# A change to a kernel

A Trainium2 kernel in Tile for eight cores. Each change is traced through the code before it is run; then its result is given, and at the end why.

## The inputs

From the reference program:

~~~python
kernel_name = 'mk_sandwich_d1_jaxref_r4_a9d572'
~~~

The reference program's inputs, by name, type and shape, before any split over the cores:

~~~text
L0_attn_x: bfloat16 [4, 512, 512]
L0_attn_W_xproj: bfloat16 [96, 512]
L0_attn_W_dt: bfloat16 [512, 64]
L0_attn_b_dt: bfloat16 [512]
L0_attn_A_log: bfloat16 [512, 16]
L0_attn_D_param: bfloat16 [512]
L0_ffn_router_w: bfloat16 [32, 512]
L0_ffn_e_bias: bfloat16 [32]
L0_ffn_W_gate: bfloat16 [32, 512, 256]
L0_ffn_W_up: bfloat16 [32, 512, 256]
L0_ffn_W_down: bfloat16 [32, 256, 512]
L0_ffn_shared_gate: bfloat16 [512, 512]
L0_ffn_shared_up: bfloat16 [512, 512]
L0_ffn_shared_down: bfloat16 [512, 512]
~~~

## The kernel

This version passes the check below. Lines that stand in the diff are not repeated here, as marked.

~~~python
import contextlib
import ml_dtypes
import numpy as np
from concourse import bass, mybir
from concourse.replica_groups import (
    PhysicalAddress,
    get_dma_mask_from_physical,
    logical_to_physical_core_id,
)
BF = mybir.dt.bfloat16
F32 = mybir.dt.float32
OP = mybir.AluOpType
AF = mybir.ActivationFunctionType
AX = mybir.AxisListType
ALL = ("core_a", "core_b", "hbm")
GROUPS = [list(range(8))]
CAP = 80
def input_shard_spec():
    return {
        "L0_attn_x": (("core_a", "core_b"), None, None),
        "L0_attn_W_dt": ("hbm", None),
        "L0_attn_b_dt": ("hbm",),
        "L0_attn_A_log": ("hbm", None),
        "L0_ffn_W_gate": (ALL, None, None),
        "L0_ffn_W_up": (ALL, None, None),
        "L0_ffn_W_down": (ALL, None, None),
    }
def rank_phys(arm, r):
    return logical_to_physical_core_id(arm.logical - arm.logical % 8 + r, arm.node_id_4)
def peer(arm, r):
    ph = rank_phys(arm, r)
    pa = PhysicalAddress.from_phys(ph, node_id=arm.node_id_4)
    return dict(
        pid=pa.pnc,
        routing_id=pa.rid,
        dma_engine_mask=get_dma_mask_from_physical(arm.pa.phys, ph),
    )
def engines_of(arm, src, dst):
    return bin(get_dma_mask_from_physical(rank_phys(arm, src), rank_phys(arm, dst))).count("1")
def const_bf():
    c = np.zeros((128, 704), np.float32)
    i = np.arange(128)
    c[:, 0:128] = np.eye(128)
    c[:, 128:256] = i[:, None] < i[None, :]
    c[:, 256:384] = 1.0
    c[:, 384:704] = np.repeat(np.arange(80), 4)[None, :]
    return c.astype(ml_dtypes.bfloat16)
def const_f32():
    c = np.zeros((128, 34 + 64 + 512), np.float32)
    c[:, 0] = np.arange(128)
    c[:, 1] = 1e-5
    c[:, 2:34] = -(np.arange(32) + 1) * 1e-30
    c[:, 34:98] = np.arange(64) % 16 != 0
    c[:, 98:610] = np.arange(512) % 16 != 0
    return c
def kernel(tc, ins, outs):
    nc = tc.nc
    POOL = mybir.EngineType.Pool
    x = ins["L0_attn_x"]
    out = outs[0][:].rearrange("b t d -> (b t) d")
    pid_v = nc.vector.partition_id()
    half_v = pid_v % 2
    tile_v = (pid_v // 2) * 4 + half_v
    with contextlib.ExitStack() as st:
        cp = st.enter_context(tc.sbuf_pool(name="const", bufs=1))
        wk = st.enter_context(tc.sbuf_pool(name="work", bufs=2))
        pp = st.enter_context(tc.psum_pool(name="ps", bufs=1))
        dp = st.enter_context(tc.tile_pool(name="dr", bufs=1, space=bass.MemoryType.DRAM))
        est = contextlib.ExitStack()
        ep = est.enter_context(tc.sbuf_pool(name="early", bufs=1))
        def ps(shape, dt=F32, name="g"):
# ... lines 72 to 78 stand in the diff
        cb = cp.tile([128, 704], BF, name="cb")
        cf = cp.tile([128, 610], F32, name="cf")
        wxp = ep.tile([96, 512], BF, name="wxp")
        wdt = ep.tile([128, 2, 64], BF, name="wdt")
        wdtT = ep.tile([65, 256], BF, name="wdtT")
        alog = ep.tile([128, 2, 16], BF, name="alog")
# ... lines 85 to 103 stand in the diff
        def weight_prep():
            pt = ps([128, 4, 96], BF)
            for k in range(4):
                nc.tensor.transpose(pt[:, k, :], wxp[:, k * 128 : (k + 1) * 128], ident[0:96, 0:96])
            nc.vector.tensor_copy(wxpT[:], pt[:])
            pt = ps([64, 2, 128], BF)
            for b in range(2):
                nc.tensor.transpose(pt[:, b, :], wdt[:, b, :], ident)
            nc.vector.tensor_copy(wdtT[0:64, :], pt[:].rearrange("p b d -> p (b d)"))
            nc.scalar.activation(aneg[:], alog[:], AF.Exp)
            nc.gpsimd.tensor_scalar(aneg[:], aneg[:], -1.0, None, OP.mult)
        wxpT = ep.tile([128, 4, 96], BF, name="wxpT")
        aneg = ep.tile([128, 2, 16], F32, name="aneg")
        mv = cp.tile([128, 4, 2], F32, name="mv")
        rs0 = cp.tile([128, 4], F32, name="rs0")
        ln0 = cp.tile([128, 4], F32, name="ln0")
        nm0 = cp.tile([128, 4], F32, name="nm0")
        xn = ep.tile([128, 4, 512], BF, name="xn")
        BC = [ep.tile([128, 2, 16, 256], BF, name=f"BC{s}") for s in range(2)]
# ... lines 123 to 128 stand in the diff
                nc.vector.bn_stats(bs[:], xs[:, t, :])
                nc.vector.bn_aggr(mv[:, t, :], bs[:])
            tt = slice(2 * s, 2 * s + 2)
            rstd_of(rs0[:, tt], mv[:, tt, 1], ln0[:, tt])
            nc.vector.scalar_tensor_tensor(nm0[:, tt], mv[:, tt, 0], -1.0, rs0[:, tt], OP.mult, OP.mult)
            for t in (2 * s, 2 * s + 1):
                nc.vector.tensor_scalar(xn[:, t, :], xs[:, t, :], rs0[:, t : t + 1], nm0[:, t : t + 1], OP.mult, OP.add)
            xnT = ep.tile([128, 4, 256], BF, name=f"xnT{s}")
            for kk in range(2):
                pt = ps([128, 2, 256], BF)
                for k in range(2):
                    for t in range(2):
                        nc.tensor.transpose(pt[:, k, t * 128 : (t + 1) * 128], xn[:, 2 * s + t, (2 * kk + k) * 128 : (2 * kk + k + 1) * 128], ident)
                (nc.vector.tensor_copy if kk else nc.scalar.copy)(xnT[:, 2 * kk : 2 * kk + 2, :], pt[:])
            xd = ps([96, 256])
            for k in range(4):
                nc.tensor.matmul(xd[:], wxpT[:, k, :], xnT[:, k, :], start=(k == 0), stop=(k == 3))
            bcT = ep.tile([96, 256], BF, name=f"bcT{s}")
            nc.vector.tensor_copy(bcT[64:96, :], xd[64:96, :])
            draw = ep.tile([65, 256], BF, name=f"draw{s}")
            nc.gpsimd.memset(draw[64:65, :], 1.0)
# ... lines 150 to 157 stand in the diff
                    )
# ... lines 159 to 165 stand in the diff
            nc.vector.scalar_tensor_tensor(delta[s][:], z[:], 0.0, na[:], OP.max, OP.add)
            nc.vector.tensor_tensor(u[s][:], delta[s][:], xnT[:, bass.ds(half_v * 2, 2), :], OP.mult)
        weight_prep()
        pre(0)
        pre(1)
        SY.dma_start(out=dpar[:], in_=ins["L0_attn_D_param"][:].unsqueeze(0).to_broadcast([128, 512]))
        SY.dma_start(out=rw[:], in_=ins["L0_ffn_router_w"][:, :])
        SY.dma_start(out=ebias[:], in_=ins["L0_ffn_e_bias"][:].unsqueeze(0).to_broadcast([128, 32]))
        rwT = cp.tile([128, 4, 32], BF, name="rwT")
        pt = ps([128, 4, 32], BF)
        for k in range(4):
            nc.tensor.transpose(pt[:, k, :], rw[:, k * 128 : (k + 1) * 128], ident[0:32, 0:32])
        nc.scalar.copy(rwT[:], pt[:])
        xo = cp.tile([128, 2, 512], F32, name="xo")
        yD = cp.tile([128, 2, 512], F32, name="yD")
        rso = cp.tile([128, 2], F32, name="rso")
        nmo = cp.tile([128, 2], F32, name="nmo")
        for j in range(2):
            own = bass.ds(half_v + 2 * j, 1)
            nc.vector.tensor_copy(rso[:, j : j + 1], rs0[:, own])
            nc.vector.tensor_copy(nmo[:, j : j + 1], nm0[:, own])
            nc.vector.tensor_copy(xo[:, j, :].unsqueeze(1), xs[:, own, :])
            nc.scalar.activation(yD[:, j, :], xo[:, j, :], AF.Identity, bias=nmo[:, j : j + 1], scale=rso[:, j : j + 1])
            nc.gpsimd.tensor_tensor(yD[:, j, :], yD[:, j, :], dpar[:], OP.mult)
# ... lines 190 to 214 stand in the diff
                            nc.tensor.matmul(yps[:, t, b * 128 : (b + 1) * 128], hc[:, i, t * 128 : (t + 1) * 128], ident, start=False, stop=last, skip_group_check=True)
            return yps
# ... lines 217 to 223 stand in the diff
        lT = cp.tile([128, 4, 256], BF, name="lT")
        nm1 = cp.tile([128, 2], F32, name="nm1")
        pay = cp.tile([128, 2, 64], BF, name="pay")
        wgt = cp.tile([128, 2, 32], BF, name="wgt")
        def exchange(j, yps):
            ysb = cp.tile([128, 2, 256], BF, name=f"ysb{j}")
            nc.scalar.copy(ysb[:], yps[:])
            with tc.collective(replica_groups=GROUPS, shared_outs=[yc[j][:]], sems=1, alternate_barrier_sems=True, stream="e1") as cc:
                (sm,) = cc.sems
                for arm in tc.SwitchCoreId([POOL], n=256):
                    me = arm.logical % 8
                    hf = me % 2
# ... lines 236 to 242 stand in the diff
            rs1, rs2, nm2, lt = t1x("rs1"), t1x("rs2"), t1x("nm2"), t1x("lt")
            nc.vector.tensor_tensor(yD[:, j, :], yD[:, j, :], yc[j][:].rearrange("p a d -> p (a d)"), OP.add)
            bs = wk.tile([128, 6], F32, name="bs")
            nc.vector.bn_stats(bs[:], yD[:, j, :])
            nc.vector.bn_aggr(mv1[:], bs[:])
            rstd_of(rs1[:], mv1[:, 1:2], lt[:])
            nc.vector.scalar_tensor_tensor(r1[:, j, :], yD[:, j, :], rs1[:], xo[:, j, :], OP.mult, OP.add)
            bs = wk.tile([128, 6], F32, name="bs")
            nc.vector.bn_stats(bs[:], r1[:, j, :])
# ... lines 252 to 258 stand in the diff
            nc.vector.scalar_tensor_tensor(nm1[:, j : j + 1], mv1[:, 0:1], -1.0, rs1[:], OP.mult, OP.mult)
            with tc.collective(replica_groups=GROUPS, shared_outs=[XA[j][:]], sems=1, stream="xa") as cc:
                (sm,) = cc.sems
                inc = cc.remote_dma_broadcast_einops(XA[j][:], x2h[:, j, :], remote_sem=sm, repeat="R p f -> S p R f")
                cc.wait_inc(sm, inc, acquire=[XA[j][:]])
            jt = slice(j * 128, (j + 1) * 128)
            for src, dst in ((x2h, hT), (x2l, lT)):
                pt = ps([128, 4, 128], BF)
                for k in range(4):
                    nc.tensor.transpose(pt[:, k, :], src[:, j, k * 128 : (k + 1) * 128], ident)
                nc.scalar.copy(dst[:, :, jt], pt[:])
            lg = ps([128, 32])
            for k in range(4):
                nc.tensor.matmul(lg[:], hT[:, k, jt], rwT[:, k, :], start=(k == 0), stop=False)
# ... lines 273 to 279 stand in the diff
            scg = sc[:].rearrange("p (g e) -> p g e", e=4)
            M = cp.tile([128, 8, 2], F32, name=f"M{j}")
            N = cp.tile([128, 8, 2], F32, name=f"N{j}")
            t1, t2, t3 = t1x("t1", 8), t1x("t2", 8), t1x("t3", 8)
            nc.vector.tensor_tensor(M[:], scg[:, :, 0:2], scg[:, :, 2:4], OP.max)
            nc.vector.tensor_tensor(N[:], scg[:, :, 0:2], scg[:, :, 2:4], OP.min)
            nc.vector.tensor_tensor(t1[:], M[:, :, 0], M[:, :, 1], OP.max)
            nc.vector.tensor_tensor(t2[:], M[:, :, 0], M[:, :, 1], OP.min)
            nc.vector.tensor_tensor(t3[:], N[:, :, 0], N[:, :, 1], OP.max)
            nc.vector.tensor_tensor(t2[:], t2[:], t3[:], OP.max)
            nc.vector.tensor_tensor(t1[:], t1[:], t2[:], OP.add)
            g8, e8, msk = t1x("g8", 8), t1x("e8", 8), t1x("msk", 32)
            mk, wun, wsum, big = t1x("mk", 32, BF), t1x("wun", 32), t1x("wsum"), t1x("big", 32)
            nc.vector.max(g8[:], t1[:])
            nc.vector.scalar_tensor_tensor(msk[:].rearrange("p (g e) -> p g e", e=4), t1[:].unsqueeze(2).to_broadcast([128, 8, 4]), g8[:, 2:3], scg, OP.is_ge, OP.mult)
            nc.vector.tensor_tensor(msk[:], msk[:], cf[:, 2:34], OP.add)
            nc.vector.max(e8[:], msk[:])
            nc.vector.tensor_scalar(mk[:], msk[:], e8[:, 3:4], None, OP.is_ge)
# ... lines 298 to 303 stand in the diff
            with tc.collective(replica_groups=GROUPS, shared_outs=[RA[j][:]], sems=1, stream="ra") as cc:
                (sm,) = cc.sems
                inc = cc.remote_dma_broadcast_einops(RA[j][:], pay[:, j, :], remote_sem=sm, repeat="R p f -> S p R f")
                cc.wait_inc(sm, inc, acquire=[RA[j][:]])
            nc.vector.scalar_tensor_tensor(wun[:], msk[:], e8[:, 3:4], sco[:], OP.is_ge, OP.mult, accum_out=wsum[:])
            nc.vector.tensor_scalar(wsum[:], wsum[:], 1e-20, None, OP.add)
            nc.vector.reciprocal(wsum[:], wsum[:])
            nc.vector.tensor_scalar(wgt[:, j, :], wun[:], wsum[:], 2.5, OP.mult, OP.mult)
        wg = cp.tile([128, 4, 4, 256], BF, name="wg")
        wu = cp.tile([128, 4, 4, 256], BF, name="wu")
        wd = cp.tile([128, 4, 2, 512], BF, name="wd")
        shT = [cp.tile([128, 4, 512], BF, name="sh" + nm) for nm in ("gate", "up", "down")]
        sgT, suT, sdT = shT
# ... lines 317 to 323 stand in the diff
                        for b in range(4):
                            nc.tensor.transpose(pt[:, b * 128 : (b + 1) * 128], raw[:, b, k * 128 : (k + 1) * 128], ident)
                        nc.scalar.copy(tr[:, k, :], pt[:])
                nc.sync.dma_start(out=wg[:], in_=ins["L0_ffn_W_gate"][:].rearrange("e (k p) i -> p e k i", p=128))
                nc.sync.dma_start(out=wu[:], in_=ins["L0_ffn_W_up"][:].rearrange("e (k p) i -> p e k i", p=128))
                nc.sync.dma_start(out=wd[:], in_=ins["L0_ffn_W_down"][:].rearrange("e (k p) d -> p e k d", p=128))
        yps0 = scan(0)
        exchange(0, yps0)
        front(0)
        yps1 = scan(1)
        load_ffn()
# ... lines 335 to 341 stand in the diff
            nc.vector.tensor_copy(totw[:, :, :, j, :], RA[j][:, :, bass.ds(pid_v * 4 + 32, 4)].rearrange("p (b h) e -> p e b h", h=2))
        totwf = totw[:].rearrange("p e b j h -> p (e b j h)")
        nc.vector.tensor_tensor_scan(pin[:].rearrange("p e t -> p (e t)"), cf[:, 34:98], totwf, 0.0, OP.mult, OP.add)
        nc.vector.tensor_tensor(pin[:].rearrange("p e t -> p (e t)"), pin[:].rearrange("p e t -> p (e t)"), totwf, OP.subtract)
        pg = cp.tile([128, 2, 4, 2, 4], BF, name="pg")
        S = lp.tile([128, 2, 8, CAP, 4], BF, name="S")
        pinv = pin[:].rearrange("p e (b j h) -> p j b h e", j=2, h=2)
        for j in range(2):
# ... lines 350 to 435 stand in the diff
            lt3 = cp.tile([128, 1], F32, name=f"lt3{j}")
            fin = cp.tile([128, 512], BF, name=f"fin{j}")
            bs = wk.tile([128, 6], F32, name="bs")
            nc.vector.bn_stats(bs[:], po[j][:])
            nc.vector.bn_aggr(mv3[:], bs[:])
# ... lines 441 to 461 stand in the diff
~~~

## The check

Each version is built for the chip and then run in the instruction-level simulator with its race detector on. The run must end, and the outputs must be finite and agree with the reference within bounds. A version can fail by a data race, a semaphore race, a deadlock, NaN or inf, wrong values, a read of memory that it has not written, or a refusal by the build. The simulator fills memory that was never written with NaN and refuses most reads of bytes that still belong to an earlier tile. Tile gives a tile its slot at its first write; tiles of one tag take their slots in the order in which the code first writes them, while other ready work may be reordered; a deadlock over slots is found when the kernel is built.

## Change 1, to the kernel above

~~~diff
--- before.py
+++ after.py
@@ -72,7 +72,8 @@
             return pp.tile(shape, dt, tag="g", bufs=6, name=name)
         def yb(shape, name):
             return pp.tile(shape, F32, tag="y", bufs=2, name=name)
-        nc.scalar.preload_act_table_set("natural_log_exp_and_others")
+        LNEXP, SILU = "natural_log_exp_and_others", "silu_and_others"
+        nc.scalar.preload_act_table_set(LNEXP)
         xs = ep.tile([128, 4, 512], BF, name="xs")
         cbt = nc.inline_tensor(const_bf(), name="cbt")
         cft = nc.inline_tensor(const_f32(), name="cft")
@@ -85,19 +86,21 @@
         dpar = ep.tile([128, 512], BF, name="dpar")
         rw = ep.tile([32, 512], BF, name="rw")
         ebias = cp.tile([128, 32], BF, name="ebias")
-        SY, AC = nc.sync, nc.scalar
+        SY = nc.sync
         SY.dma_start(out=xs[:, 0, :], in_=x[0, 0:128, :])
-        AC.dma_start(out=xs[:, 1, :], in_=x[0, 128:256, :])
-        SY.dma_start(out=cf[:], in_=cft[:])
-        AC.dma_start(out=cb[:], in_=cbt[:])
+        SY.dma_start(out=xs[:, 1, :], in_=x[0, 128:256, :])
         SY.dma_start(out=wxp[:], in_=ins["L0_attn_W_xproj"][:, :])
-        AC.dma_start(out=wdt[:], in_=ins["L0_attn_W_dt"][:].rearrange("(b p) r -> p b r", p=128))
+        SY.dma_start(out=cb[:], in_=cbt[:])
+        SY.dma_start(out=wdt[:], in_=ins["L0_attn_W_dt"][:].rearrange("(b p) r -> p b r", p=128))
+        SY.dma_start(out=wdtT[64:65, :], in_=ins["L0_attn_b_dt"][:].unsqueeze(0))
         SY.dma_start(out=alog[:], in_=ins["L0_attn_A_log"][:].rearrange("(b p) n -> p b n", p=128))
-        SY.dma_start(out=wdtT[64:65, :], in_=ins["L0_attn_b_dt"][:].unsqueeze(0))
         SY.dma_start(out=xs[:, 2, :], in_=x[0, 256:384, :])
         SY.dma_start(out=xs[:, 3, :], in_=x[0, 384:512, :])
+        SY.dma_start(out=cf[:], in_=cft[:])
+        epst = cp.tile([128, 1], F32, name="epst")
+        nc.vector.memset(epst[:], 1e-5)
         ident, tri, ones, iota = cb[:, 0:128], cb[:, 128:256], cb[:, 256:384], cb[:, 384:704]
-        slotp, eps = cf[:, 0:1], cf[:, 1:2]
+        slotp, eps = cf[:, 0:1], epst[:]
         def rstd_of(dst, var, tmp):
             nc.scalar.activation(tmp, var, AF.Ln, bias=eps)
             nc.scalar.activation(dst, tmp, AF.Exp, scale=-0.5)
@@ -123,6 +126,7 @@
         delta = [ep.tile([128, 2, 256], F32, name=f"delta{s}") for s in range(2)]
         u = [ep.tile([128, 2, 256], BF, name=f"u{s}") for s in range(2)]
         last_bc = [None]
+        Bfirst = []
         def pre(s):
             for t in (2 * s, 2 * s + 1):
                 bs = wk.tile([128, 6], F32, name="bs")
@@ -150,8 +154,15 @@
             nc.scalar.copy(draw[0:64, :], xd[0:64, :])
             bcd = dp.tile([32, 256], BF, name=f"bcd{s}")
             nc.sync.dma_start(out=bcd[:], in_=bcT[64:96, :])
-            for g in range(4):
-                for w in range(2):
+            if s == 0:
+                for hf in range(2):
+                    bp = ps([128, 2, 256])
+                    for i in range(2):
+                        n = 2 * hf + i
+                        nc.tensor.matmul(bp[:, i, :], ident[64:96, 64 + n : 65 + n].to_broadcast([32, 128]), bcT[64:96, :], start=True, stop=True)
+                    Bfirst.append(bp)
+            for g, w in (((1, 0), (0, 1), (2, 0), (1, 1), (3, 0), (2, 1), (3, 1), (0, 0)) if s == 0 else [(g, w) for g in range(4) for w in range(2)]):
+                if True:
                     last_bc[0] = nc.sync.dma_start(
                         out=BC[s][:, w, 4 * g : 4 * g + 4, :].rearrange("p n l -> p (n l)"),
                         in_=bcd[16 * w + 4 * g : 16 * w + 4 * g + 4, :].rearrange("n l -> (n l)").unsqueeze(0).to_broadcast([128, 1024]),
@@ -159,7 +170,7 @@
             z = ps([128, 2, 256])
             for b in range(2):
                 nc.tensor.matmul(z[:, b, :], wdtT[:, b * 128 : (b + 1) * 128], draw[:], start=True, stop=True)
-            na = ep.tile([128, 2, 256], F32, name=f"na{s}")
+            na = ep.tile([128, 2, 256], F32, name="na")
             nc.scalar.activation(na[:], z[:], AF.Abs)
             nc.scalar.activation(na[:], na[:], AF.Exp, scale=-1.0)
             nc.scalar.activation(na[:], na[:], AF.Ln, bias=1.0)
@@ -190,25 +201,45 @@
         zero = cp.tile([128, 512], BF, name="zero")
         nc.gpsimd.memset(zero[:], 0.0)
         carry = ep.tile([128, 2, 16, 1], BF, name="carry")
+        NDA = 3
+        dAt = [ep.tile([128, 4, 256], F32, name=f"dAt{i}") for i in range(NDA)]
+        for t_ in dAt:
+            nc.gpsimd.memset(t_[:, :, 0:1], 0.0)
+        dA0 = ep.tile([128, 2, 16], F32, name="dA0")
+        cnt = [0]
+        ON_POOL = {(0, 0, 3), (0, 1, 1), (0, 1, 3), (1, 0, 1), (1, 0, 3), (1, 1, 1)}
         def scan(s):
             yps = yb([128, 2, 256], f"yps{s}")
             nc.tensor.matmul(yps[:].rearrange("p a d -> p (a d)"), zero[:, 0:128], zero[:], start=True, stop=False, skip_group_check=True)
+            if s == 1:
+                for b in range(2):
+                    nc.gpsimd.tensor_scalar(dA0[:, b, :], aneg[:, b, :], delta[1][:, b, 0:1], None, OP.mult)
+                nc.scalar.activation(dA0[:], dA0[:], AF.Exp)
+                nc.gpsimd.tensor_tensor(dA0[:], dA0[:], carry[:].rearrange("p b n o -> p b (n o)"), OP.mult)
             for b in range(2):
                 for g in range(4):
+                    gs = slice(4 * g, 4 * g + 4)
                     dbx = ep.tile([128, 4, 256], BF, name="dbx", bufs=3)
-                    eng = nc.gpsimd if (g == 3 and b == 1) else nc.vector
-                    eng.tensor_tensor(dbx[:], u[s][:, b : b + 1, :].to_broadcast([128, 4, 256]), BC[s][:, 0, 4 * g : 4 * g + 4, :], OP.mult)
-                    h = ep.tile([128, 4, 256], BF, name="hh", bufs=4)
+                    if (s, b, g) == (0, 0, 0):
+                        for hf in range(2):
+                            nc.vector.tensor_tensor(dbx[:, 2 * hf : 2 * hf + 2, :], u[s][:, b : b + 1, :].to_broadcast([128, 2, 256]), Bfirst[hf][:], OP.mult)
+                    else:
+                        eng = nc.gpsimd if (s, b, g) in ON_POOL else nc.vector
+                        eng.tensor_tensor(dbx[:], u[s][:, b : b + 1, :].to_broadcast([128, 4, 256]), BC[s][:, 0, gs, :], OP.mult)
+                    dA = dAt[cnt[0] % NDA]
+                    cnt[0] += 1
                     for i in range(4):
                         n = 4 * g + i
-                        dA = ep.tile([128, 256], F32, name="dA", bufs=8)
-                        nc.scalar.activation(dA[:], delta[s][:, b, :], AF.Exp, scale=aneg[:, b, n : n + 1])
-                        init = 0.0 if s == 0 else carry[:, b, n, :]
-                        nc.vector.tensor_tensor_scan(h[:, i, :], dA[:], dbx[:, i, :], init, OP.mult, OP.add)
+                        nc.scalar.activation(dA[:, i, 1:256], delta[s][:, b, 1:256], AF.Exp, scale=aneg[:, b, n : n + 1])
+                    if s == 1:
+                        nc.gpsimd.tensor_tensor(dbx[:, :, 0:1], dbx[:, :, 0:1], dA0[:, b, gs].unsqueeze(2), OP.add)
+                    h = ep.tile([128, 4, 256], BF, name="hh", bufs=4)
+                    nc.vector.tensor_tensor_scan(h[:].rearrange("p n l -> p (n l)"), dA[:].rearrange("p n l -> p (n l)"), dbx[:].rearrange("p n l -> p (n l)"), 0.0, OP.mult, OP.add)
                     if s == 0:
-                        nc.gpsimd.tensor_copy(carry[:, b, 4 * g : 4 * g + 4, :], h[:, :, 255:256])
+                        nc.gpsimd.tensor_copy(carry[:, b, gs, :], h[:, :, 255:256])
                     hc = ep.tile([128, 4, 256], BF, name="hc", bufs=3)
-                    nc.gpsimd.tensor_tensor(hc[:], h[:], BC[s][:, 1, 4 * g : 4 * g + 4, :], OP.mult)
+                    eng = nc.vector if (s, b, g) == (1, 1, 3) else nc.gpsimd
+                    eng.tensor_tensor(hc[:], h[:], BC[s][:, 1, gs, :], OP.mult)
                     for i in range(4):
                         last = b == 1 and g == 3 and i == 3
                         for t in range(2):
@@ -217,7 +248,7 @@
         yc = [cp.tile([128, 2, 256], BF, name=f"yc{j}") for j in range(2)]
         XA = [cp.tile([128, 8, 512], BF, name=f"XA{j}") for j in range(2)]
         RA = [cp.tile([128, 8, 64], BF, name=f"RA{j}") for j in range(2)]
-        r1 = cp.tile([128, 2, 512], F32, name="r1")
+        r1 = yD
         x2h = cp.tile([128, 2, 512], BF, name="x2h")
         x2l = cp.tile([128, 2, 512], BF, name="x2l")
         hT = cp.tile([128, 4, 256], BF, name="hT")
@@ -236,7 +267,7 @@
                     cc.remote_dma(yc[j][:, hf, :], ysb[:, 1 - hf, :], remote_sem=sm, **peer(arm, me ^ 1))
                     cc.remote_dma(yc[j][:, hf, :], ysb[:, hf, :], remote_sem=sm, **peer(arm, me))
                     cc.wait_inc(sm, engines_of(arm, me, me) + engines_of(arm, me ^ 1, me), acquire=[yc[j][:]])
-        def front(j):
+        def front(j, after_logits=None, after_pos=None):
             def t1x(name, w=1, dt=F32):
                 return cp.tile([128, w], dt, name=f"{name}{j}")
             mv1, mv2 = t1x("mv1", 2), t1x("mv2", 2)
@@ -252,7 +283,7 @@
             nc.vector.bn_aggr(mv2[:], bs[:])
             rstd_of(rs2[:], mv2[:, 1:2], lt[:])
             nc.vector.scalar_tensor_tensor(nm2[:], mv2[:, 0:1], -1.0, rs2[:], OP.mult, OP.mult)
-            x2f = wk.tile([128, 512], F32, name="x2f")
+            x2f = wk.tile([128, 512], F32, tag="f512", bufs=1, name="x2f")
             nc.vector.tensor_scalar(x2h[:, j, :], r1[:, j, :], rs2[:], nm2[:], OP.mult, OP.add)
             nc.scalar.activation(x2f[:], r1[:, j, :], AF.Identity, bias=nm2[:], scale=rs2[:])
             nc.vector.tensor_tensor(x2l[:, j, :], x2f[:], x2h[:, j, :], OP.subtract)
@@ -273,7 +304,9 @@
             for k in range(4):
                 nc.tensor.matmul(lg[:], lT[:, k, jt], rwT[:, k, :], start=False, stop=(k == 3))
             sco, sc = t1x("sco", 32), t1x("sc", 32)
-            nc.scalar.activation(sco[:], lg[:], AF.Exp, scale=-1.0)
+            sco_i = nc.scalar.activation(sco[:], lg[:], AF.Exp, scale=-1.0)
+            if after_logits is not None:
+                after_logits(sco_i)
             nc.vector.tensor_scalar(sco[:], sco[:], 1.0, None, OP.add)
             nc.vector.reciprocal(sco[:], sco[:])
             nc.vector.tensor_tensor(sc[:], sco[:], ebias[:], OP.add)
@@ -298,6 +331,8 @@
             pos = ps([128, 2, 32])
             nc.tensor.matmul(pos[:, 0, :], tri, mk[:], start=True, stop=True)
             nc.tensor.matmul(pos[:, 1, :], ones, mk[:], start=True, stop=True)
+            if after_pos is not None:
+                after_pos()
             nc.vector.tensor_scalar(big[:], mk[:], -1000.0, 1000.0, OP.mult, OP.add)
             nc.vector.tensor_tensor(pay[:, j, 0:32], pos[:, 0, :], big[:], OP.add)
             nc.vector.tensor_copy(pay[:, j, 32:64], pos[:, 1, :])
@@ -317,7 +352,7 @@
         def load_ffn():
             with tc.issue_after(last_bc[0].ins):
                 for tr, nm in zip(shT, ("gate", "up", "down")):
-                    raw = wk.tile([128, 4, 512], BF, name="shraw", bufs=1)
+                    raw = wk.tile([128, 4, 512], BF, name="shraw", bufs=3)
                     nc.sync.dma_start(out=raw[:], in_=ins["L0_ffn_shared_" + nm][:].rearrange("(b p) d -> p b d", p=128))
                     for k in range(4):
                         pt = ps([128, 512], BF)
@@ -335,7 +370,26 @@
         exchange(1, yps1)
         est.close()
         lp = st.enter_context(tc.sbuf_pool(name="late", bufs=1))
-        front(1)
+        HsT = lp.tile([128, 4, 256], BF, name="HsT")
+        def shared(ib):
+            gu = ps([128, 2, 256])
+            for w, sT in enumerate((sgT, suT)):
+                for k in range(4):
+                    nc.tensor.matmul(gu[:, w, :], sT[:, k, ib * 128 : (ib + 1) * 128], hT[:, k, :], start=(k == 0), stop=(k == 3))
+            sg = wk.tile([128, 256], F32, name="sg")
+            nc.scalar.activation(sg[:], gu[:, 0, :], AF.Silu)
+            nc.vector.tensor_tensor(HsT[:, ib, :], sg[:], gu[:, 1, :], OP.mult)
+        def after_logits(ins_):
+            with tc.issue_after(ins_.ins):
+                nc.scalar.preload_act_table_set(SILU)
+            shared(0)
+            shared(1)
+        def after_pos():
+            shared(2)
+            shared(3)
+        PE = mybir.EngineType.PE
+        late = st.enter_context(tc.manual_schedule(engines={PE}))
+        front(1, after_logits, after_pos)
         totw = cp.tile([128, 4, 4, 2, 2], F32, name="totw")
         pin = cp.tile([128, 4, 16], F32, name="pin")
         for j in range(2):
@@ -350,86 +404,95 @@
             nc.vector.tensor_tensor(pg[:, j], RA[j][:, :, bass.ds(pid_v * 4, 4)].rearrange("p (b h) e -> p b h e", h=2), pinv[:, j], OP.add)
         for j in range(2):
             for q in range(4):
-                nc.vector.tensor_tensor(
+                s_ins = nc.vector.tensor_tensor(
                     S[:, j, 2 * q : 2 * q + 2],
                     pg[:, j, q].unsqueeze(2).to_broadcast([128, 2, CAP, 4]),
                     iota.rearrange("p (s e) -> p s e", e=4).unsqueeze(1).to_broadcast([128, 2, CAP, 4]),
                     OP.is_equal,
                 )
-        XT = lp.tile([128, 4, 4, CAP], BF, name="XT")
-        for k in range(4):
-            xp = ps([128, CAP, 4])
-            for t in range(16):
-                j, r = t // 8, t % 8
-                nc.tensor.matmul(xp[:], XA[j][:, r, k * 128 : (k + 1) * 128], S[:, j, r], start=(t == 0), stop=(t == 15))
-            (nc.vector.tensor_copy if k % 2 else nc.scalar.copy)(XT[:, k, :, :], xp[:].rearrange("p s e -> p e s"))
-        tota = cp.tile([128, 32, 4, 2, 2], F32, name="tota")
-        pall = cp.tile([128, 32, 16], F32, name="pall")
+                if j == 0 and q == 3:
+                    mid_s = s_ins
+        tota = lp.tile([128, 32, 4, 2, 2], F32, name="tota")
+        pall = lp.tile([128, 32, 16], F32, name="pall")
         for j in range(2):
             nc.scalar.copy(tota[:, :, :, j, :], RA[j][:, :, 32:64].rearrange("p (b h) e -> p e b h", h=2))
         totaf = tota[:].rearrange("p e b j h -> p (e b j h)")
-        nc.vector.tensor_tensor_scan(pall[:].rearrange("p e t -> p (e t)"), cf[:, 98:610], totaf, 0.0, OP.mult, OP.add)
-        ST, WB = [], []
-        for j in range(2):
-            off = cp.tile([128, 32], F32, name=f"off{j}")
-            tv = bass.ds(tile_v + 2 * j, 1)
-            nc.vector.tensor_tensor(off[:].unsqueeze(2), pall[:, :, tv], tota[:].rearrange("p e b j h -> p e (b j h)")[:, :, tv], OP.subtract)
-            pw = cp.tile([128, 64], BF, name=f"pw{j}")
-            nc.vector.tensor_tensor(pw[:, 0:32], pay[:, j, 0:32], off[:], OP.add)
-            nc.vector.tensor_copy(pw[:, 32:64], wgt[:, j, :])
-            pt = ps([64, 128], BF)
-            nc.tensor.transpose(pt[:], pw[:], ident)
-            pwT = cp.tile([64, 128], BF, name=f"pwT{j}")
-            nc.vector.tensor_copy(pwT[:], pt[:])
-            pwd = dp.tile([64, 128], BF, name=f"pwd{j}")
-            nc.sync.dma_start(out=pwd[:], in_=pwT[:])
+        ST = []
+        pwd = dp.tile([64, 256], BF, name="pwd")
+        pwT = lp.tile([64, 256], BF, name="pwT")
+        with tc.issue_after(mid_s.ins):
+            nc.vector.tensor_tensor_scan(pall[:].rearrange("p e t -> p (e t)"), cf[:, 98:610], totaf, 0.0, OP.mult, OP.add)
+            pws = []
+            for j in range(2):
+                off = cp.tile([128, 32], F32, name=f"off{j}")
+                tv = bass.ds(tile_v + 2 * j, 1)
+                nc.vector.tensor_tensor(off[:].unsqueeze(2), pall[:, :, tv], tota[:].rearrange("p e b j h -> p e (b j h)")[:, :, tv], OP.subtract)
+                pw = cp.tile([128, 64], BF, name=f"pw{j}")
+                nc.vector.tensor_tensor(pw[:, 0:32], pay[:, j, 0:32], off[:], OP.add)
+                nc.gpsimd.tensor_copy(pw[:, 32:64], wgt[:, j, :])
+                pws.append(pw)
+        XT = lp.tile([128, 4, 4, CAP], BF, name="XT")
+        xps = [ps([128, CAP, 4]) for _ in range(4)]
+        def disp(t):
+            j, r = t // 8, t % 8
+            for k in range(4):
+                nc.tensor.matmul(xps[k][:], XA[j][:, r, k * 128 : (k + 1) * 128], S[:, j, r], start=(t == 0), stop=(t == 15))
+        for t in range(10):
+            disp(t)
+        pt = ps([64, 2, 128], BF)
+        for j in range(2):
+            nc.tensor.transpose(pt[:, j, :], pws[j][:], ident)
+        for t in range(10, 16):
+            disp(t)
+        nc.scalar.copy(pwT[:], pt[:].rearrange("p j t -> p (j t)"))
+        nc.sync.dma_start(out=pwd[:], in_=pwT[:])
+        for j in range(2):
             S_ = lp.tile([CAP, 32, 128], BF, name=f"ST{j}")
             W_ = lp.tile([CAP, 32, 128], BF, name=f"WB{j}")
-            nc.sync.dma_start(out=S_[:].rearrange("p e t -> p (e t)"), in_=pwd[0:32, :].rearrange("e t -> (e t)").unsqueeze(0).to_broadcast([CAP, 4096]))
-            nc.sync.dma_start(out=W_[:].rearrange("p e t -> p (e t)"), in_=pwd[32:64, :].rearrange("e t -> (e t)").unsqueeze(0).to_broadcast([CAP, 4096]))
-            nc.vector.tensor_scalar(S_[:], S_[:], slotp[0:CAP, :], None, OP.is_equal)
-            nc.vector.tensor_tensor(S_[:], S_[:], W_[:], OP.mult)
-            ST.append(S_)
+            nc.sync.dma_start(out=S_[:], in_=pwd[0:32, j * 128 : (j + 1) * 128].unsqueeze(0).to_broadcast([CAP, 32, 128]))
+            nc.sync.dma_start(out=W_[:], in_=pwd[32:64, j * 128 : (j + 1) * 128].unsqueeze(0).to_broadcast([CAP, 32, 128]))
+            ST.append((S_, W_))
+        for k in range(4):
+            (nc.vector.tensor_copy if k % 2 else nc.scalar.copy)(XT[:, k, :, :], xps[k][:].rearrange("p s e -> p e s"))
+        po = [yb([128, 512], f"po{j}") for j in range(2)]
+        for j in range(2):
+            for ib in range(4):
+                nc.tensor.matmul(po[j][:], HsT[:, ib, j * 128 : (j + 1) * 128], sdT[:, ib, :], start=(ib == 0), stop=False)
         Yall = lp.tile([CAP, 8, 4, 512], BF, name="Yall")
-        Ye = [cp.tile([CAP, 512], BF, name=f"Ye{e}") for e in range(4)]
-        nc.scalar.preload_act_table_set("silu_and_others")
+        Ye = [lp.tile([CAP, 512], BF, name=f"Ye{e}") for e in range(4)]
+        Hes = []
+        for e in range(4):
+            gu = ps([128, 4, CAP])
+            for w, ww in enumerate((wg, wu)):
+                for ib in range(2):
+                    for k in range(4):
+                        nc.tensor.matmul(gu[:, 2 * w + ib, :], ww[:, e, k, ib * 128 : (ib + 1) * 128], XT[:, k, e, :], start=(k == 0), stop=(k == 3))
+            sg = wk.tile([128, 2, CAP], F32, name="sge")
+            silu_i = nc.scalar.activation(sg[:], gu[:, 0:2, :], AF.Silu)
+            He = wk.tile([128, 2, CAP], BF, name="He", bufs=4)
+            nc.vector.tensor_tensor(He[:], sg[:], gu[:, 2:4, :], OP.mult)
+            Hes.append(He)
+        with tc.issue_after(silu_i.ins):
+            nc.scalar.preload_act_table_set(LNEXP)
         with tc.collective(replica_groups=GROUPS, shared_outs=[Yall[:]], sems=4, stream="ya") as cc:
             for e in range(4):
-                gu = ps([128, 4, CAP])
-                for w, ww in enumerate((wg, wu)):
-                    for ib in range(2):
-                        for k in range(4):
-                            nc.tensor.matmul(gu[:, 2 * w + ib, :], ww[:, e, k, ib * 128 : (ib + 1) * 128], XT[:, k, e, :], start=(k == 0), stop=(k == 3))
-                sg = wk.tile([128, 2, CAP], F32, name="sge")
-                nc.scalar.activation(sg[:], gu[:, 0:2, :], AF.Silu)
-                He = wk.tile([128, 2, CAP], BF, name="He", bufs=4)
-                nc.vector.tensor_tensor(He[:], sg[:], gu[:, 2:4, :], OP.mult)
                 yp = ps([CAP, 512])
                 for ib in range(2):
-                    nc.tensor.matmul(yp[:], He[:, ib, :], wd[:, e, ib, :], start=(ib == 0), stop=(ib == 1))
+                    nc.tensor.matmul(yp[:], Hes[e][:, ib, :], wd[:, e, ib, :], start=(ib == 0), stop=(ib == 1))
                 nc.scalar.copy(Ye[e][:, 0:256], yp[:, 0:256])
                 nc.vector.tensor_copy(Ye[e][:, 256:512], yp[:, 256:512])
                 inc = cc.remote_dma_broadcast_einops(Yall[:, :, e, :], Ye[e][:], remote_sem=cc.sems[e], repeat="R p f -> S p R f")
                 cc.wait_inc(cc.sems[e], inc, acquire=[Yall[:, :, e, :]])
-        HsT = cp.tile([128, 4, 256], BF, name="HsT")
-        for ib in range(4):
-            gu = ps([128, 2, 256])
-            for w, sT in enumerate((sgT, suT)):
-                for k in range(4):
-                    nc.tensor.matmul(gu[:, w, :], sT[:, k, ib * 128 : (ib + 1) * 128], hT[:, k, :], start=(k == 0), stop=(k == 3))
-            sg = wk.tile([128, 256], F32, name="sg")
-            nc.scalar.activation(sg[:], gu[:, 0, :], AF.Silu)
-            nc.vector.tensor_tensor(HsT[:, ib, :], sg[:], gu[:, 1, :], OP.mult)
-        po = [yb([128, 512], f"po{j}") for j in range(2)]
-        for j in range(2):
-            for ib in range(4):
-                nc.tensor.matmul(po[j][:], HsT[:, ib, j * 128 : (j + 1) * 128], sdT[:, ib, :], start=(ib == 0), stop=False)
-        nc.scalar.preload_act_table_set("natural_log_exp_and_others")
+        for j in range(2):
+            S_, W_ = ST[j]
+            nc.vector.tensor_scalar(S_[:], S_[:], slotp[0:CAP, :], None, OP.is_equal)
+            for q in range(2):
+                nc.vector.tensor_tensor(S_[:, 16 * q : 16 * q + 16], S_[:, 16 * q : 16 * q + 16], W_[:, 16 * q : 16 * q + 16], OP.mult)
         ov = out.rearrange("(b j h p) d -> p j b h d", p=128, j=2, h=2)
         for j in range(2):
             for e in range(4):
                 for r in range(8):
-                    nc.tensor.matmul(po[j][:], ST[j][:, r * 4 + e, :], Yall[:, r, e, :], start=False, stop=(e == 3 and r == 7))
+                    nc.tensor.matmul(po[j][:], ST[j][0][:, r * 4 + e, :], Yall[:, r, e, :], start=False, stop=(e == 3 and r == 7))
             mv3 = cp.tile([128, 2], F32, name=f"mv3{j}")
             rs3 = cp.tile([128, 1], F32, name=f"rs3{j}")
             nm3 = cp.tile([128, 1], F32, name=f"nm3{j}")
@@ -441,21 +504,22 @@
             rstd_of(rs3[:], mv3[:, 1:2], lt3[:])
             nc.vector.scalar_tensor_tensor(nm3[:], mv3[:, 0:1], -1.0, rs3[:], OP.mult, OP.mult)
             nc.vector.tensor_tensor(nm3[:], nm3[:], nm1[:, j : j + 1], OP.add)
-            ff = wk.tile([128, 512], F32, name="ff")
+            ff = wk.tile([128, 512], F32, tag="f512", bufs=1, name="ff")
             for q in range(2):
                 qs = slice(q * 256, (q + 1) * 256)
                 nc.scalar.activation(ff[:, qs], po[j][:, qs], AF.Identity, bias=nm3[:], scale=rs3[:])
                 nc.vector.tensor_tensor(fin[:, qs], ff[:, qs], r1[:, j, qs], OP.add)
-            with tc.collective(replica_groups=GROUPS, shared_outs=[XA[j][:]], sems=1, alternate_barrier_sems=True, stream=f"gt{j}") as cc:
-                (sm,) = cc.sems
+            with tc.collective(replica_groups=GROUPS, shared_outs=[XA[j][:]], sems=2, alternate_barrier_sems=True, stream=f"gt{j}") as cc:
                 for arm in tc.SwitchCoreId([POOL], n=256):
                     me = arm.logical % 8
                     if me == 0:
                         cc.wait_entry_barrier(synchronizes=[XA[j][:]])
-                        cc.wait_inc(sm, sum(engines_of(arm, r, 0) for r in range(1, 8)), acquire=[XA[j][:]])
+                        cc.wait_inc(cc.sems[0], sum(engines_of(arm, r, 0) for r in range(1, 4)), acquire=[XA[j][:, 1:4, :]])
+                        cc.wait_inc(cc.sems[1], sum(engines_of(arm, r, 0) for r in range(4, 8)), acquire=[XA[j][:, 4:8, :]])
                     else:
-                        cc.remote_dma(XA[j][:, me, :], fin[:], remote_sem=sm, **peer(arm, 0))
+                        cc.remote_dma(XA[j][:, me, :], fin[:], remote_sem=cc.sems[me // 4], **peer(arm, 0))
             nc.sync.dma_start(out=ov[:, j, 0, 0], in_=fin[:])
-            ob = XA[j][:].rearrange("p (b h) d -> p h b d", h=2)
-            nc.sync.dma_start(out=ov[:, j, :, 1], in_=ob[:, 1])
-            nc.scalar.dma_start(out=ov[:, j, 1:4, 0], in_=ob[:, 0, 1:4])
+            nc.sync.dma_start(out=ov[:, j, 0, 1], in_=XA[j][:, 1, :])
+            nc.scalar.dma_start(out=ov[:, j, 1], in_=XA[j][:, 2:4, :])
+            nc.sync.dma_start(out=ov[:, j, 2], in_=XA[j][:, 4:6, :])
+            nc.scalar.dma_start(out=ov[:, j, 3], in_=XA[j][:, 6:8, :])
~~~

### Trace

1. Hunks in order.
 - Table-set names.
 - Input DMAs all on SP, `cf` last, `epst` memset replaces the eps column.
 - `Bfirst`: two PSUM tiles of tag g, and a new order of the BC loads in `pre(0)`.
 - `na` becomes one slot.
 - `scan`: three persistent `dAt` tiles, `dA0`, one flattened scan per (b, g), other engines.
 - `r1 = yD`; tag `f512` with one slot; `shraw` with three.
 - Callbacks in `front`; `shared` moved forward; PE manual schedule.
 - Dispatch with four open `xps`; `pwd`/`pwT` merged; expert loop split; ST products moved.
 - Final gather with two semaphores and four output DMAs.

2. Load hunk. Could something read `cf` or eps before it is written? `eps` is now `epst[:]`, written by `nc.vector.memset(epst[:], 1e-5)` before `rstd_of` is called. `slotp` and the `cf` masks are read much later, behind a tracked DMA. The removed AC transfers reappear one for one on SP: xs 1, cb, wdt.

3. `Bfirst`. `ident[64:96, 64 + n : 65 + n]` is 1 only at partition 64+n, so the K=32 product over `bcT[64:96, :]` copies row n to all 128 outputs. hf=0 gives n=0,1; hf=1 gives n=2,3, exactly g=0 of B. Both operands start at partition 64, so the row tile agrees. A [128,2,256] fp32 tile is 2048 B, one bank. The second `start=True` clears bits, not the data of i=0, as the Trainium skill says of first_mm in its PSUM page. The reader, `nc.vector.tensor_tensor` into `dbx`, has only one PSUM input. A zero column step in the stationary operand lies inside the FWL step range; for the rest the Trainium skill does not say it is barred.

4. Do two held g banks starve the pool? Six slots: bp0, bp1, then z, two pt, xd, z, and the rwT pt. Their release is the (0,0,0) `dbx`, which needs `u[0]` and a dbx slot only, nothing of `pre(1)`. Even a strict rotation that gives z of `pre(1)` the bank of bp0 waits on work that can run. PE is not yet manually scheduled here. No cycle.

5. BC order list: (1,0),(0,1),(2,0),(1,1),(3,0),(2,1),(3,1),(0,0), all eight, so BC[0] is complete for b=1, g=0. `last_bc` is overwritten by `pre(1)`.

6. Scan. First trip s=0,b=0,g=0: `dA` is dAt[0]; column 0 of each n was memset to 0 and Exp writes 1:256, so all 1024 elements are written. In the flat scan, elements 0, 256, 512, 768 have factor 0: h = 0·prev + dbx, which restarts each n. Trip 3 reuses dAt[0]; the Exp waits for the earlier scan as a tracked WAR, and column 0 is never rewritten. s=1: the initial term is exp(delta0·A)·carry, added to `dbx[:, :, 0:1]`. `dA0` is computed for both b from `delta[1][:, b, 0:1]` and the whole `carry`, which scan(0) filled in 8 trips. The aneg factor and the Exp match the other columns. Last trip (1,1,3): hc on vector, `last` still closes yps. Question: does bf16 `dbx` lose accuracy? It rounds the injected sum once, of the same size as the bf16 rounding of carry, and the scan's output was bf16 already. The Pool instructions touch only SBUF.

7. `r1 = yD`. `scalar_tensor_tensor(r1[:, j, :], yD[:, j, :], ...)` is elementwise at identical addresses, and the last reader of old yD, `bn_stats`, precedes it. Nothing printed reads old yD[:, j] afterwards; j=1's slice is separate.

8. Space. Early: dA 8192 to 12288, na minus 2048, dA0 128. work: shraw +8192, x2f/ff from 8192 to 2048, net about +2 KiB. const loses r1 4096, HsT 2048, tota 2048, pall 2048, Ye 4096. late gains about 10.7 KiB of the moved ones. Both phases shrink.

9. PE order from `front(1)`: two pt, lg, gu0, gu1, pos, gu2, gu3, xps×4, pt, po, gu×4, yp×4. Could the order lock against slots? At the `pt` after disp(9), four xps are open and pt takes the fifth slot; gu0 to gu3 are released by Silu and the HsT product, which need nothing later on PE. `pt` needs `pws`: DVE scan and off behind `mid_s` (S j=0), plus a Pool copy of wgt. None needs disp(10). disp(10) to disp(15) need S j=1, on DVE, also independent of later PE work. The first expert gu needs XT, whose copies release xps. po takes the y banks of yps0/yps1, released by the `ysb` copies. The expert gu tiles are released before yp needs them, and `He` has four slots for four held tiles. This closes without a cycle.

10. Interleaved xps groups: each tile owns a bank (320 fp32, 1280 B), so its t=0 clear touches no other group. po opens with ib=0, and the combine continues with start=False in its own bank; nothing else writes it.

11. `shared` reads `hT[:, k, :]` over 256 columns; both halves are copied before lg. sgT, suT and sdT come from `load_ffn` earlier. The Silu preload is tied behind `sco_i`; should an activation meet the wrong set, the Trainium skill's ScalarE page says the back end places a load before it.

12. Merged `pwd`: [64,256], j in columns j·128; `S_` reads rows 0:32 and `W_` rows 32:64 of that column block, matching `pw` 0:32 and 32:64. Ranges 0:16 and 16:32 of the product cover all 32. `ST[j][0]` picks S_.

13. Gather: senders 1 to 3 use `cc.sems[0]`, 4 to 7 `cc.sems[1]` (me // 4), and core 0's waits sum the same ranks. Does any output DMA read an unacquired row? XA 1 and 2:4 lie in 1:4; 4:6 and 6:8 lie in 4:8; row 0 is replaced by `fin`. Row 2b+h goes to `ov[:, j, b, h]`, as before. The entry barrier on the whole of XA[j] remains, covering the dispatch reads of the old contents.

14. No fault was established. The riskiest new access is the flattened scan with persistent `dAt`, closed by the memset of column 0 and the 1:256 write. Next is the fixed PE order, closed by `pws` having no dependence on later PE work. What remains open is how the builder treats the manual schedule and the zero-step weights. The forecast is a pass.

Verdict before the run: it passes the check (chance of passing: 83 in 100).

### Result

The version passed the check.

## Why change 1 passed

A near version deadlocked:

~~~text
concourse.bass_interp.DeadlockException: Deadlock detected!
Tile dA0_303 (needed by I-1350, InstTensorScalarPtr from kernel.py::216) is waiting for a slot of tag 'dA0' (without tag= or offset=, a tile's tag is its name) of pool 'early' (bufs=1); all of that tag's slots are held by dA0_297.
Tile dbx_1411 (needed by I-1412, InstTensorTensor from kernel.py::228) is waiting for a slot of tag 'dbx' (without tag= or offset=, a tile's tag is its name) of pool 'early' (bufs=3); all of that tag's slots are held by dbx_1354, dbx_1373, dbx_1392.
If the tiles on a line above must be live at the same time, raise bufs= for their tag or give some of them another tag.
[cut]
~~~

From that version to this one:

~~~diff
--- before.py
+++ after.py
@@ -203,5 +203,5 @@
         carry = ep.tile([128, 2, 16, 1], BF, name="carry")
         NDA = 3
-        dAt = [ep.tile([128, 4, 256], F32, name=f"dA{i}") for i in range(NDA)]
+        dAt = [ep.tile([128, 4, 256], F32, name=f"dAt{i}") for i in range(NDA)]
         for t_ in dAt:
             nc.gpsimd.memset(t_[:, :, 0:1], 0.0)
~~~

Tiles of one pool with no `tag=` or `offset=` share slots by name, here `bufs=1` in `early`. The message states this, and the Tile rules agree. The scratch tiles are named `name=f"dAt{i}"`, so dAt0, dAt1 and dAt2 each have a slot apart from the seed tile `dA0 = ep.tile([128, 2, 16], F32, name="dA0")`.

The near version named them `name=f"dA{i}"`, so the first scratch tile had the seed's tag. The message says so: "Tile dA0_303 ... is waiting for a slot of tag 'dA0'", held by dA0_297. The holder is the scratch tile, whose first write is the memset of `t_[:, :, 0:1]`. The waiter is the `nc.gpsimd.tensor_scalar(dA0[:, b, :], ...)` of `scan(1)`.

The holder cannot be freed. `dAt[cnt[0] % NDA]` picks it at counts 0, 3, 6, 9, 12 and 15, and counts 8 to 15 belong to `scan(1)`. Each of those trips adds `dA0[:, b, gs]` to `dbx` before its scan, so the seed waits on work that waits on the seed. The second line fits: dbx_1354, dbx_1373 and dbx_1392, likely the first three `dbx` tiles of `scan(1)`, hold all three slots and dbx_1411 waits. The build finds the cycle, so no program results.

The trace in hindsight. The forecast was right, but the trace did not check the place where this nearly broke. Step 6 verified the values of the `dAt` scan (column 0 zeroed, seed added) and those reasons stand. Neither it nor step 14 compared the names of `dAt` and `dA0`, and the slot search of steps 4 and 9 covered the PSUM banks, a `dbx` slot and the `He` slots, but not the tags of the scan's scratch tiles.

Step 8 is false in "late gains about 10.7 KiB": `HsT`, `tota`, `pall` and `Ye` are 2048 + 2048 + 2048 + 4096 bytes, and `pwT` adds 512, in all 10752 bytes, which is 10.5 KiB. The conclusion that both phases shrink holds.

The pass settles for the build and simulator the two doubts step 14 left open, the manual PE schedule and the zero-step weights. On a chip both are not run.

To carry over. When a change adds tiles named by an f-string in a pool with one buffer, expand the names and compare them with every other tile name of that pool. Where the tiles have no `tag=`, no `offset=` and no `bufs=` of their own, a shared name there is a shared slot, and it deadlocks if the first tile is still used by work that needs the second.
